# A change to a kernel

A Trainium2 kernel in raw Bass. Each change is traced through the code before it is run; then its result is given, and at the end why.

## The inputs

From the reference program:

~~~python
kernel_name = 'mk_xattn_seq_d4_seqx_r8_5ddb6a'
~~~

The reference program's inputs, by name, type and shape:

~~~text
x: float32 [16, 128, 256]
ctx_2048: float32 [16, 128, 256]
mask_BxS2_ik0: int32 [16, 128]
mask_1x1xSxS2_fc1: float32 [1, 1, 128, 128]
mask_Bx1xSxS2_ff1: float32 [16, 1, 128, 128]
L0_xattn_Wq: float32 [128, 128]
L0_xattn_Wk: float32 [128, 128]
L0_xattn_Wv: float32 [128, 128]
L0_xattn_Wo: float32 [128, 128]
L0_xattn_ln_q_g: float32 [128]
L0_xattn_ln_q_b: float32 [128]
L0_xattn_ln_kv_g: float32 [128]
L0_xattn_ln_kv_b: float32 [128]
L0_xattn_ffn_ln_g: float32 [128]
L0_xattn_ffn_ln_b: float32 [128]
L0_xattn_W1: float32 [128, 256]
L0_xattn_b1: float32 [256]
L0_xattn_W2: float32 [256, 128]
L0_xattn_b2: float32 [128]
L1_xattn_q_w: float32 [256, 256]
L1_xattn_q_b: float32 [256]
L1_xattn_kv_w: float32 [256, 512]
L1_xattn_kv_b: float32 [512]
L1_xattn_out_w: float32 [256, 256]
L1_xattn_out_b: float32 [256]
L1_xattn_postnorm_w: float32 [256]
L1_xattn_mlp_w1: float32 [256, 1024]
L1_xattn_mlp_b1: float32 [1024]
L1_xattn_mlp_w2: float32 [1024, 256]
L1_xattn_mlp_b2: float32 [256]
L2_xattn_ln1_scale: float32 [256]
L2_xattn_ln1_offset: float32 [256]
L2_xattn_wq1: float32 [256, 2048]
L2_xattn_bq1: float32 [2048]
L2_xattn_wk1: float32 [256, 2048]
L2_xattn_bk1: float32 [2048]
L2_xattn_wv1: float32 [256, 2048]
L2_xattn_bv1: float32 [2048]
L2_xattn_wo1: float32 [2048, 256]
L2_xattn_bo1: float32 [256]
L2_xattn_bias_k1: float32 [1, 1, 16, 128]
L2_xattn_bias_v1: float32 [1, 1, 16, 128]
L2_xattn_ln2_scale: float32 [256]
L2_xattn_ln2_offset: float32 [256]
L2_xattn_wq2: float32 [256, 2048]
L2_xattn_bq2: float32 [2048]
L2_xattn_wk2: float32 [256, 2048]
L2_xattn_bk2: float32 [2048]
L2_xattn_wv2: float32 [256, 2048]
L2_xattn_bv2: float32 [2048]
L2_xattn_wo2: float32 [2048, 256]
L2_xattn_bo2: float32 [256]
L2_xattn_bias_k2: float32 [1, 1, 16, 128]
L2_xattn_bias_v2: float32 [1, 1, 16, 128]
L2_xattn_ln_mlp_scale: float32 [256]
L2_xattn_ln_mlp_offset: float32 [256]
L2_xattn_w_fc1: float32 [256, 1024]
L2_xattn_b_fc1: float32 [1024]
L2_xattn_w_fc2: float32 [1024, 256]
L2_xattn_b_fc2: float32 [256]
L3_xattn_ln1_s: float32 [256]
L3_xattn_ln1_b: float32 [256]
L3_xattn_w_qkv: float32 [256, 768]
L3_xattn_b_qkv: float32 [768]
L3_xattn_w_ao: float32 [256, 256]
L3_xattn_b_ao: float32 [256]
L3_xattn_ln2_s: float32 [256]
L3_xattn_ln2_b: float32 [256]
L3_xattn_w_q: float32 [256, 256]
L3_xattn_b_q: float32 [256]
L3_xattn_w_kv: float32 [256, 512]
L3_xattn_b_kv: float32 [512]
L3_xattn_w_co: float32 [256, 256]
L3_xattn_b_co: float32 [256]
L3_xattn_ln3_s: float32 [256]
L3_xattn_ln3_b: float32 [256]
L3_xattn_w1: float32 [256, 1024]
L3_xattn_b1: float32 [1024]
L3_xattn_w2: float32 [1024, 256]
L3_xattn_b2: float32 [256]
~~~

## The kernel

This version passes the check below. Parts that the changes do not touch are left out, as marked.

~~~python
from contextlib import ExitStack
import numpy as np
import concourse.bass as bass
from concourse import mybir
F32 = mybir.dt.float32
F32R = mybir.dt.float32r
BF16 = mybir.dt.bfloat16
I32 = mybir.dt.int32
ALU = mybir.AluOpType
ACT = mybir.ActivationFunctionType
AX = mybir.AxisListType.X
P = 128
B = 16
D = 256
S = 128
H = 16
BANK = 512
SLOT = 32
# ... lines 19 to 24 stand in the diff
    ("l2_bo1", 2),
    ("l2_ln2_g", 2), ("l2_ln2_b", 2), ("l2_bq2", 16), ("l2_bk2", 16), ("l2_bias_k2", 16), ("l2_bias_v2", 16),
    ("l2_bo2", 2),
    ("l2_lnm_g", 2), ("l2_lnm_b", 2), ("l2_b1", 8),
    ("l3_ln1_g", 2), ("l3_ln1_b", 2), ("l3_q_b1", 2), ("l3_k_b1", 2), ("l3_v_b1", 2),
    ("l3_ln2_g", 2), ("l3_ln2_b", 2), ("l3_q_b2", 2), ("l3_k_b2", 2), ("l3_v_b2", 2),
    ("l3_ln3_g", 2), ("l3_ln3_b", 2), ("l3_b1", 8),
]
COL_AT = {}
# ... lines 34 to 41 stand in the diff
    def __init__(self, ap, full, free, jobs):
        self.ap, self.full, self.free, self.jobs = ap, full, free, jobs
    def nth(self, step, job):
        return step * self.jobs + job + 1
class Step:
    def __init__(self, i, k, per):
        self.i, self.k, self.per = i, k, per
        self.n = i * per + k
# ... lines 50 to 79 left out
def clear_semaphores(nc, sems):
    for s in sems:
        nc.gpsimd.sem_clear(s)
    nc.all_engine_barrier()
def load_constants(c):
    nc = c.nc
    loaded, made, shapes_loaded = (c.lasting(n) for n in ("constants_loaded", "constants_made", "shapes_loaded"))
    with nc.Block() as block:
        @block.sync
        def _(sync):
            sync.dma_start(c.shapes[:, :], c.dram["shapes"]).then_inc(shapes_loaded, 16)
            sync.dma_start(c.cols[:, :], c.dram["cols"]).then_inc(loaded, 16)
            sync.dma_start(c.rows[:, :], c.dram["rows"].rearrange("(a n) -> a n", a=1).to_broadcast([P, N_ROWS]))\
                .then_inc(loaded, 16)
            mine = [n for n in WEIGHTS_01 if n.startswith("l0")]
            for name in mine:
                sync.dma_start(c.w[name][:, :, :], c.dram[name]).then_inc(loaded, 16)
            sync.dma_start(c.pos[:, :, :], c.dram["pos"]).then_inc(loaded, 16)
            sync.wait_ge(loaded, 16 * (3 + len(mine)))
        @block.gpsimd
        def _(pool):
            pool.memset(c.ident[:, :], 0.0).then_inc(made, 1)
# ... lines 102 to 115 left out
def load_weights(sync, c, names, loaded):
    for name in names:
        sync.dma_start(c.w[name][:, :, :], c.dram[name]).then_inc(loaded, 16)
def inverse_root(pool, c, chain, at, value, out, eps, n):
    small = c.epsilons[:, 0 if eps == 1e-5 else 1:1 if eps == 1e-5 else 2].unsqueeze(1).to_broadcast([P, n, 1])
    pool.tensor_tensor(out=out, in0=value, in1=small, op=ALU.add).then_inc(chain, 1)
    pool.wait_ge(chain, at + 1)
    return pool.tensor_tensor(out=out, in0=out, in1=c.minus_half[:, 0:n].unsqueeze(2), op=ALU.pow)
def product(pe, out, left, right, start, stop):
    for n, (a, b) in enumerate(((0, 0), (1, 0), (0, 1))):
        last = pe.matmul(out, left[a], right[b], start=(start and n == 0), stop=(stop and n == 2))
    return last
def upper_half(ap):
    return ap.bitcast(BF16)[:, 1::2]
# ... lines 130 to 135 left out
def norm_transposed(c, name, gamma, beta, add=None, ahead_of=None):
    nc = c.nc
    with ExitStack() as ctx:
        def sb(n, shape, dt=F32):
            return ctx.enter_context(nc.sbuf_tensor(f"{name}_{n}", shape, dt))
        sems = []
        def sem(n):
            sems.append(ctx.enter_context(nc.semaphore(f"{name}_{n}")))
            return sems[-1]
        staged = sb("staged", [P, 2, 2, S])
        stats = sb("stats", [P, 2, 6])
        mean_var = sb("mean_var", [P, 2, 2])
        rstd = sb("rstd", [P, 2, 1])
        xn = sb("xn", [P, 2, D])
        psum = [ctx.enter_context(nc.psum_tensor(f"{name}_psum{i}", [P, BANK], F32)) for i in range(4)]
        added = [Bank(psum[i], sem(f"added_full{i}"), sem(f"added_free{i}"), 1) for i in range(2)]
        turned = [Bank(psum[2 + i], sem(f"turned_full{i}"), sem(f"turned_free{i}"), 1) for i in range(2)]
        acc_staged = sem("acc_staged")
        stats_done = sem("stats_done")
        var_done = sem("var_done")
        rstd_done = sem("rstd_done")
        pool_chain = sem("pool_chain")
        xn_done = sem("xn_done")
# ... lines 159 to 173 left out
        block = ctx.enter_context(nc.Block())
        def turn(s):
            return s.i + s.k // 2 + 1
        @block.sync
        def _(sync):
            for bank in added + turned:
                sync.sem_inc(bank.free, 1)
            if ahead_of:
                sync.dma_start(value_rows[:, :, :], c.dram[f"l2_rows{ahead_of}"].rearrange("(a v) n -> a v n", a=1)
                               .to_broadcast([P, 2, H * P])).then_inc(rows_loaded, 16)
                sync.dma_start(wq_T[:, :, :], c.dram[f"l2_wq_T{ahead_of}"]).then_inc(wq_loaded, 16)
# ... lines 185 to 273 left out
            def split(parts, full, done):
                high, low = (part[:, :, :, :].rearrange("p t b s -> p (t b s)") for part in parts)
                dve.tensor_copy(high, full).then_inc(done, 1)
                dve.wait_ge(done, 1)
                dve.tensor_tensor(out=low, in0=full, in1=high.bitcast(F32), op=ALU.subtract).then_inc(done, 1)
# ... lines 279 to 305 left out
def mlp(c, name, w1, b1, w2, func, width, hidden, finish, load_ahead=None):
# ... lines 307 to 311 left out
    with ExitStack() as ctx:
        def sb(n, shape, dt=F32):
            return ctx.enter_context(nc.sbuf_tensor(f"{name}_{n}", shape, dt))
        sems = []
        def sem(n):
            sems.append(ctx.enter_context(nc.semaphore(f"{name}_{n}")))
            return sems[-1]
# ... lines 319 to 321 left out
        psum = [ctx.enter_context(nc.psum_tensor(f"{name}_psum{i}", [P, BANK], F32)) for i in range(8)]
# ... lines 323 to 329 left out
        block = ctx.enter_context(nc.Block())
# ... lines 331 to 346 left out
        def _(pool):
            if not channels:
                with pool.Fori(0, B) as b:
                    pool.tensor_tensor(out=c.x[:, b, :], in0=c.x[:, b, :], in1=c.row(finish), op=ALU.add)\
                        .then_inc(bias_added, 1)
# ... lines 352 to 432 left out
        self.scale = scale
# ... lines 434 to 442 left out
LAYER0 = Narrow("l0", 1, 256, 256, 8, 8.0 ** -0.5, 1, 3, 6, """
    stream0 tail1 stream1 tail2 stream2 score0 stream3 begin0 score1 stream4 score2 score3 tail3 score4
    score5 tail4 begin1 stream5 score6 stream6 score7 begin2 stream7 tail5 stream8 score8 tail6 stream9
    score9 stream10 score10 stream11 score11 score12 stream12 score13 stream13 score14 score15 parts end
    stream14 stream15 turn early0 stream16 early1 early2 blocks""")
# ... lines 448 to 458 left out
def narrow_attention(c, z):
    nc = c.nc
    l0, l1 = z is LAYER0, z is LAYER1
    masked = z.name.startswith("l3")
    cross = z is LAYER3_CROSS
    with ExitStack() as ctx:
        def sb(n, shape, dt=F32):
            return ctx.enter_context(nc.sbuf_tensor(f"{z.name}_{n}", shape, dt))
        sems = []
        def sem(n):
            sems.append(ctx.enter_context(nc.semaphore(f"{z.name}_{n}")))
            return sems[-1]
        QK = sb("QK", [P, 2, z.ct * (z.nq + z.nk)])
        QT = [QK[:, p, 0:z.ct * z.nq].rearrange("p (t q) -> p t q", t=z.ct) for p in range(2)]
        KT = [QK[:, p, z.ct * z.nq:].rearrange("p (t k) -> p t k", t=z.ct) for p in range(2)]
        split = l0 or l1
# ... lines 475 to 482 left out
        V = sb("V", [P, 2, z.kt, H, SLOT])
        neg_max_T = sb("neg_max_T", [P, 2, z.nq], BF16)
        width = z.ct * P
        neg_max = sb("neg_max", [P, z.qt, H])
        neg_max_bf = sb("neg_max_bf", [P, z.qt, P], BF16)
        PT = sb("PT", [P, 3, BANK])
        ctx_den = sb("ctx_den", [P, 4, z.nq])
        rden = sb("rden", [P, z.qt, H, 1])
        ctx_q = sb("ctx_q", [P, z.qt, H, z.dh])
        ctx_T = sb("ctx_T", [P, z.ct, z.nq])
        per = 4 if l0 else 2
        x_T = sb("x_T", [P, per, 4 * P])
        if l0:
            x_in = sb("x_in", [P, 2, 4, P])
# ... lines 497 to 499 left out
            x_in = sb("x_in", [P, 2, D])
# ... lines 501 to 506 left out
            stats = sb("stats", [P, 4, 6])
            mean_var = sb("mean_var", [P, 4, 2])
            rstd = sb("rstd", [P, 4, 1])
            xn = sb("xn", [P, 4, P])
        if l0 or l1:
            r = sb("r", [P, z.qt, width])
            rn = sb("rn", [P, z.qt, width])
            stats_b = sb("stats_b", [P, 2, 6])
            mean_var_b = sb("mean_var_b", [P, 2, 2])
            rstd_b = sb("rstd_b", [P, 2, 1])
# ... lines 517 to 528 left out
        banks = [ctx.enter_context(nc.psum_tensor(f"{z.name}_psum{i}", [P, BANK], F32)) for i in range(8)]
# ... lines 530 to 532 left out
        front = group(0, "front", 2, z.early_jobs + z.score_jobs + 1)
        turned = group(2, "turned", 2, z.turned_jobs)
# ... lines 535 to 544 left out
        set_up = sem("set_up")
        x_loaded = [sem(f"x_loaded{p}") for p in range(2)]
# ... lines 547 to 550 left out
        x_ready = sem("x_ready")
        stats_done = sem("stats_done")
        var_done = sem("var_done")
        rstd_done = sem("rstd_done")
        rstd_part = sem("rstd_part")
        xn_done = sem("xn_done")
# ... lines 557 to 560 left out
        low_ready = sem("low_ready")
# ... lines 562 to 564 left out
        probs_ready = sem("probs_ready")
        rden_done = sem("rden_done")
        stats_b_done = sem("stats_b_done")
        var_b_done = sem("var_b_done")
        rstd_b_part = sem("rstd_b_part")
        rstd_b_done = sem("rstd_b_done")
        rn_done = sem("rn_done")
        ctx.callback(clear_semaphores, nc, sems)
        block = ctx.enter_context(nc.Block())
# ... lines 574 to 578 left out
        def run(eng, stages):
            def period(early_step, score_step, stream_step, tail_step):
                for entry in z.schedule:
                    stage = entry.rstrip("0123456789")
                    step = {"begin": early_step, "early": early_step, "blocks": early_step,
                            "stream": stream_step, "tail": tail_step}.get(stage, score_step)
                    if stage in stages and step is not None:
                        stages[stage](step, int(entry[len(stage):] or 0))
            pipelined4(eng, B, per, period)
        N_JOB = z.early_jobs + z.score_jobs
        T, Q_JOB, K_JOB, V_JOBS = 0, (2 if l1 else 1), 1, ([3, 4] if l1 else [2])
        TURN = list(range(1, 1 + z.qt))
        CTX_T = z.qt + 1
        OUT = CTX_T + 1
# ... lines 593 to 708 left out
                    pool.tensor_tensor(out=x, in0=n, in1=c.pair("l0_q_g"), op=ALU.mult).then_inc(scaled, 1)
                    pool.wait_ge(scaled, b.n + 1)
                    pool.tensor_tensor(out=x, in0=x, in1=c.pair("l0_q_b"), op=ALU.add).then_inc(ln_done, 1)
# ... lines 712 to 741 left out
            def score(b, j):
                if masked:
                    bk, k = F(z.early_jobs + j)
                    pool.wait_ge(bk.free, bk.nth(b.n, k) + 1)
                    p = b.k % 2 if cross else 0
                    pool.tensor_tensor(out=by_head(s_biased[:, j % 2, :]), in0=by_head(s_masked[:, j % 2, :]),
                                       in1=all_heads(mask_add[:, p, 0, :]), op=ALU.add).then_inc(s_ready, 1)
            def tail(b, m):
                if TAIL and m == OUT:
                    pool.wait_ge(var_b_done, b.n + 1)
                    n = z.qt
                    inverse_root(pool, c, rstd_b_part, b.n, mean_var_b[:, 0:n, 1:2], rstd_b[:, 0:n, :],
                                 1e-5 if l0 else 1e-6, n).then_inc(rstd_b_done, 1)
# ... lines 755 to 855 left out
            def turn(b, _):
                bk, k = F(N_JOB)
                pe.wait_ge(max_done, b.times(3, 3))
                pe.wait_ge(bk.free, bk.nth(b.n, k))
                for q in range(z.qt):
                    last = pe.transpose(bk.ap[:, :].bitcast(BF16)[:, q * P:(q + 1) * P], neg_max_bf[:, q, :],
                                        c.ident_bf[:, :])
                last.then_inc(bk.full, 1)
# ... lines 864 to 1046 left out
        def _(dve):
# ... lines 1048 to 1098 left out
            def score(b, j):
# ... lines 1100 to 1126 left out
            def turn(b, _):
                bk, k = F(N_JOB)
                dve.wait_ge(bk.full, bk.nth(b.n, k))
                dve.tensor_copy(neg_max_T[:, b.k % 2, :], bk.ap[:, :].bitcast(BF16)[:, 0:z.nq]).then_inc(bk.free, 1)
            def shift(b, n):
# ... lines 1132 to 1135 left out
                if n >= 2:
                    dve.wait_ge(probs_ready, b.times(4, n - 1))
                dve.tensor_tensor(out=t_shifted[:, n % 2, :], in0=t_masked[:, n % 3, :], in1=bk.ap[:, :],
                                  op=ALU.add).then_inc(bk.free, 1)
            def stream(b, n):
                if masked:
                    if n < z.turned_jobs:
# ... lines 1143 to 1145 left out
                        dve.tensor_tensor(out=by_head(t_masked[:, n % 3, :]), in0=by_head(bk.ap[:, :]),
                                          in1=all_heads(mask_mul[:, p, 1, :]), op=ALU.mult).then_inc(bk.free, 1)
# ... lines 1148 to 1155 left out
            def tail(b, m):
                p = b.k % 2
                bk, k = K(m)
                if m in TURN:
                    q = m - TURN[0]
                    dve.wait_ge(bk.full, bk.nth(b.n, k))
                    slots = bk.ap[:, :].rearrange("p (h s) -> p h s", h=H)
                    dve.reciprocal(rden[:, q, :, :], slots[:, :, z.dh:z.dh + 1]).then_inc(rden_done, 1)
                    dve.wait_ge(rden_done, b.times(z.qt, q + 1))
                    dve.tensor_tensor(out=ctx_q[:, q, :, :], in0=slots[:, :, 0:z.dh],
                                      in1=rden[:, q, :, :].to_broadcast([P, H, z.dh]), op=ALU.mult).then_inc(bk.free, 1)
                elif m == OUT:
# ... lines 1168 to 1181 left out
                    if l0:
                        for q in range(z.qt):
                            last = dve.bn_stats(stats_b[:, q, :], r[:, q, :])
                        last.then_inc(stats_b_done, 1)
                        dve.wait_ge(stats_b_done, b.n + 1)
# ... lines 1187 to 1189 left out
                        last.then_inc(var_b_done, 1)
                        dve.wait_ge(rstd_b_done, b.n + 1)
# ... lines 1192 to 1195 left out
                    else:
                        dve.tensor_tensor_reduce(out=rn[:, 0, :], in0=r[:, 0, :], in1=r[:, 0, :], scale=1.0 / D,
                                                 scalar=0.0, op0=ALU.mult, op1=ALU.add,
                                                 accum_out=mean_var_b[:, 0, 1:2]).then_inc(var_b_done, 1)
                        dve.wait_ge(rstd_b_done, b.n + 1)
                        dve.tensor_scalar(out=rn[:, 0, :], in0=r[:, 0, :], scalar1=rstd_b[:, 0, :], scalar2=None,
# ... lines 1202 to 1207 stand in the diff
    T = G * S
    scale = float(P) ** -0.5
    steps = H * G
    with ExitStack() as ctx:
        def sb(n, shape, dt=F32):
            return ctx.enter_context(nc.sbuf_tensor(f"l2h{a}_{n}", shape, dt))
        sems = []
        def sem(n):
            sems.append(ctx.enter_context(nc.semaphore(f"l2h{a}_{n}")))
            return sems[-1]
# ... lines 1218 to 1220 left out
        V = sb("V", [P, 2, G, P + 1])
# ... lines 1222 to 1227 left out
        PT = sb("PT", [P, T])
        den = sb("den", [P, G])
        rden = sb("rden", [P, G])
        ctx_q = sb("ctx_q", [P, G, P])
        ctx_T = sb("ctx_T", [P, T])
# ... lines 1233 to 1235 left out
        banks = [ctx.enter_context(nc.psum_tensor(f"l2h{a}_psum{i}", [P, BANK], F32)) for i in range(8)]
        def bank(n, what, jobs):
            return Bank(banks[n], sem(f"{what}_full"), sem(f"{what}_free"), jobs)
# ... lines 1239 to 1246 left out
        set_up = sem("set_up")
# ... lines 1248 to 1251 left out
        low_ready = sem("low_ready")
        ctx_low_ready = sem("ctx_low_ready")
        probs_ready = sem("probs_ready")
        den_done = sem("den_done")
        ctx.callback(clear_semaphores, nc, sems)
        block = ctx.enter_context(nc.Block())
# ... lines 1258 to 1261 left out
        def _(sync):
# ... lines 1263 to 1265 left out
            def load(h, p):
                sync.dma_start(weights[:, p, :, :], c.dram[f"l2_heads{a}"][h].rearrange("w p n -> p w n"))\
                    .then_inc(weights_loaded[p], 16)
# ... lines 1269 to 1275 left out
        def _(pool):
            pool.memset(shift[:, :], 0.0).then_inc(set_up, 1)
            pool.memset(V[:, :, :, P:P + 1], 1.0).then_inc(set_up, 1)
# ... lines 1279 to 1301 left out
        def _(pe):
# ... lines 1303 to 1319 left out
            def values(s):
                g = s.k % G
                pe.wait_ge(v_bank.free, s.n + 1)
                for i in range(G):
                    for t in range(2):
                        last = pe.matmul(v_bank.ap[:, i * P:(i + 1) * P], c.ctx_T[:, t, g * G + i, :],
                                         front_w(s, 2)[:, t, :], start=(t == 0), stop=(t == 1))
                last.then_inc(v_bank.full, 1)
# ... lines 1328 to 1400 left out
        def _(act):
# ... lines 1402 to 1409 left out
            def q_or_k(s, which):
# ... lines 1411 to 1413 left out
                act.activation(dst, bk.ap[:, :], ACT.Identity, bias=vector(s, which),
                               scale=1.0).then_inc(bk.free, 1)
# ... lines 1416 to 1422 left out
            def context(s):
                act.wait_ge(pv_bank[0].full, pv_bank[0].nth(s.n, 1))
                act.activation(ctx_T_parts[0][:, :], pv_bank[0].ap[:, :], ACT.Identity, bias=vector(s, 3), scale=1.0)
                act.activation(ctx_T[:, :], pv_bank[0].ap[:, :], ACT.Identity, bias=vector(s, 3), scale=1.0)\
                    .then_inc(pv_bank[0].free, 1)
# ... lines 1428 to 1440 left out
        def _(dve):
            dve.wait_ge(set_up, 2)
            def values(s):
                dve.wait_ge(v_bank.full, s.n + 1)
                bias = c.value_bias[:, bass.ds(head(s) * P, P)].unsqueeze(1).to_broadcast([P, G, P])
                dve.tensor_tensor(out=V[:, s.k % 2, :, 0:P], in0=v_bank.ap[:, :].rearrange("p (i d) -> p i d", i=G),
                                  in1=bias, op=ALU.add).then_inc(v_bank.free, 1)
            def maxima(s):
# ... lines 1449 to 1459 left out
                dve.scalar_tensor_tensor(out=shift[:, G:2 * G], in0=max_all[:, :], scalar=-1.0, in1=shift[:, 0:G],
                                         op0=ALU.mult, op1=ALU.subtract).then_inc(max_done, 1)
# ... lines 1462 to 1471 left out
            def context(s):
                p = s.k % 2
                dve.wait_ge(extra_ready, s.n + 1)
                for j, bk in enumerate(pv_bank):
# ... lines 1476 to 1478 left out
                    dve.tensor_tensor(out=den[:, two].unsqueeze(2), in0=extra_prob[:, p, two].unsqueeze(2),
                                      in1=pv[:, :, P:P + 1], op=ALU.add).then_inc(den_done, 1)
                    dve.wait_ge(den_done, s.times(4, 2 * j + 1))
                    dve.reciprocal(rden[:, two], den[:, two]).then_inc(den_done, 1)
# ... lines 1483 to 1486 left out
            def output(s, t):
# ... lines 1488 to 1490 left out
                dve.tensor_tensor(out=acc, in0=acc, in1=o_bank[t].ap[:, :], op=ALU.add).then_inc(o_bank[t].free, 1)
# ... lines 1492 to 1503 left out
def build(nc, dram, out):
    c = Chip()
    c.nc, c.dram, c.out = nc, dram, out
    with ExitStack() as ctx:
        def sb(n, shape, dt=F32):
            return ctx.enter_context(nc.sbuf_tensor(n, shape, dt))
        c.x_flat = sb("x", [P, B * D])
        c.x = c.x_flat[:, :].rearrange("p (b d) -> p b d", b=B)
        c.nT_flat = sb("nT", [P, 2 * B * S])
        c.nT = c.nT_flat[:, :].rearrange("p (t b s) -> p t b s", t=2, b=B)
        c.acc_flat = sb("acc", [P, 2 * B * S])
        c.acc = c.acc_flat[:, :].rearrange("p (t b s) -> p t b s", t=2, b=B)
        c.cols = sb("cols", [P, N_COLS])
        c.rows = sb("rows", [P, N_ROWS])
        c.ident = sb("ident", [P, P])
# ... lines 1519 to 1530 left out
        c.select16 = c.select[:, 0:H]
        c.select4 = c.select[:, H:H + 4]
        def col(name, t):
            at, n = COL_AT[name]
# ... lines 1535 to 1546 stand in the diff
        c.l2_loaded = c.lasting("l2_loaded")
        c.l3_loaded = c.lasting("l3_weights_loaded")
        def load_layer2(sync):
            load_weights(sync, c, WEIGHTS_2, c.l2_loaded)
            for t in range(2):
                tile = dram["ctx_T"][:, t * P:(t + 1) * P, :].rearrange("b p s -> p b s")
                sync.dma_start(c.ctx_T[:, t, :, :], tile).then_inc(c.l2_loaded, 16)
        with ExitStack() as early:
            for name in WEIGHTS_01:
                c.w[name] = early.enter_context(nc.sbuf_tensor(name, list(WEIGHTS_01[name]), F32))
# ... lines 1557 to 1563 stand in the diff
                c.w[name] = ctx.enter_context(nc.sbuf_tensor(name, list(WEIGHTS_2[name]), F32, side="right"))
            c.ctx_T_flat = ctx.enter_context(nc.sbuf_tensor("ctx_T_all", [P, 2 * B * S], F32, side="right"))
            c.ctx_T = c.ctx_T_flat[:, :].rearrange("p (t b s) -> p t b s", t=2, b=B)
            mlp(c, "l1_mlp", c.w["l1_w1"], "l1_b1", c.w["l1_w2"], ACT.Gelu_apprx_tanh, D, FF, "l1_b2", load_layer2)
        with ExitStack() as late:
            with ExitStack() as two:
                shape = [P, 2, B, S]
# ... lines 1571 to 1573 left out
                c.value_bias = two.enter_context(nc.sbuf_tensor("value_bias", [P, H * P], F32))
                for a in (1, 2):
                    norm_transposed(c, f"l2_norm{a}", f"l2_ln{a}_g", f"l2_ln{a}_b",
                                    add="l2_bo1" if a == 2 else None, ahead_of=a)
# ... lines 1578 to 1593 left out
LAYER1_WEIGHTS = [name for name in WEIGHTS_01 if name.startswith("l1")]
# ... lines 1595 to 1600 left out
def positions():
    pos = np.arange(2 * P, dtype=np.float32)[:, None]
# ... lines 1603 to 1607 left out
def laid_out(i):
# ... lines 1609 to 1611 left out
    a["ctx_T"] = g["ctx_2048"].transpose(0, 2, 1)
    a["mask"] = g["mask_BxS2_ik0"]
    a["mask_T"] = g["mask_BxS2_ik0"].T
    m = g["mask_1x1xSxS2_fc1"][0, 0]
# ... lines 1616 to 1621 stand in the diff
    kv_b = g["L1_xattn_kv_b"].reshape(D, 2)
# ... lines 1623 to 1629 stand in the diff
        "l2_w1": g["L2_xattn_w_fc1"], "l2_w2": g["L2_xattn_w_fc2"],
        "l3_wq": qkv[:, 0:D], "l3_wk": qkv[:, D:2 * D], "l3_wv": qkv[:, 2 * D:], "l3_wao": g["L3_xattn_w_ao"],
        "l3_wqc": g["L3_xattn_w_q"], "l3_wkc": kvc[:, 0:D], "l3_wvc": kvc[:, D:], "l3_wco": g["L3_xattn_w_co"],
        "l3_w1": g["L3_xattn_w1"], "l3_w2": g["L3_xattn_w2"],
    }
# ... lines 1635 to 1640 stand in the diff
        "l1_b1": g["L1_xattn_mlp_b1"],
        "l2_lnm_g": g["L2_xattn_ln_mlp_scale"], "l2_lnm_b": g["L2_xattn_ln_mlp_offset"], "l2_b1": g["L2_xattn_b_fc1"],
        "l3_ln1_g": g["L3_xattn_ln1_s"], "l3_ln1_b": g["L3_xattn_ln1_b"],
        "l3_q_b1": b_qkv[0:D], "l3_k_b1": b_qkv[D:2 * D], "l3_v_b1": b_qkv[2 * D:],
# ... lines 1645 to 1648 left out
    for n in (1, 2):
        vec[f"l2_ln{n}_g"] = g[f"L2_xattn_ln{n}_scale"]
        vec[f"l2_ln{n}_b"] = g[f"L2_xattn_ln{n}_offset"]
        for v in ("bq", "bk", "bias_k", "bias_v", "bo"):
            vec[f"l2_{v}{n}"] = g[f"L2_xattn_{v}{n}"].reshape(-1)
        a[f"l2_wq_T{n}"] = g[f"L2_xattn_wq{n}"].reshape(D, H, P).transpose(2, 1, 0)
        a[f"l2_rows{n}"] = np.stack([g[f"L2_xattn_{v}{n}"].reshape(-1) for v in ("bv", "bias_v")])
        by_head = [g[f"L2_xattn_w{v}{n}"].reshape(2, P, H, P).transpose(2, 1, 0, 3).reshape(H, P, D) for v in "qkv"]
# ... lines 1657 to 1664 stand in the diff
    a["rows"] = np.concatenate([rows[name] for name in ROWS])
    pe = positions().reshape(2, P, P).transpose(1, 0, 2)
    a["pos"] = np.concatenate([pe, pe], 1)
    p, h = np.arange(P)[:, None], np.arange(H)[None, :]
# ... lines 1669 to 1672 left out
def kernel(**inputs):
# ... lines 1674 to 1677 left out
    dram = {k: nc.dram_tensor(f"in_{k}", v.shape, mybir.dt.from_np(v.dtype), kind="ExternalInput").ap()
# ... lines 1679 to 1683 left out
~~~

## The check

Each version is built for the chip and then run in the instruction-level simulator with its race detector on. The run must end, and the outputs must be finite and agree with the reference within bounds. A version can fail by a data race, a semaphore race, a deadlock, NaN or inf, wrong values, a read of memory that it has not written, or a refusal by the build. The simulator fills memory that was never written with NaN and refuses most reads of bytes that still belong to an earlier tile.

## Change 1, to the kernel above

~~~diff
--- before.py
+++ after.py
@@ -19,6 +19,7 @@
 FF = 1024
 NEG = -1.0e30
 COLUMNS = [
+    ("l0_q_g", 1), ("l0_q_b", 1), ("l0_kv_g", 1), ("l0_kv_b", 1),
     ("l0_ffn_g", 1), ("l0_ffn_b", 1), ("l0_b1", 2), ("l0_b2", 1),
     ("l1_q_b", 2), ("l1_k_b", 2), ("l1_v_b", 2), ("l1_post", 2), ("l1_b1", 8),
     ("l2_ln1_g", 2), ("l2_ln1_b", 2), ("l2_bq1", 16), ("l2_bk1", 16), ("l2_bias_k1", 16), ("l2_bias_v1", 16),
@@ -34,8 +35,8 @@
 for _name, _n in COLUMNS:
     COL_AT[_name] = (sum(n for _, n in COLUMNS[:len(COL_AT)]), _n)
 N_COLS = sum(n for _, n in COLUMNS)
-ROWS = ["l0_q_g", "l0_kv_g", "l0_q_b", "l0_kv_b", "l1_out_b", "l1_b2", "l2_b2", "l3_ao_b", "l3_co_b", "l3_b2"]
-ROW_LEN = {n: (S if n.startswith("l0") else D) for n in ROWS}
+ROWS = ["l1_out_b", "l1_b2", "l2_b2", "l3_ao_b", "l3_co_b", "l3_b2"]
+ROW_LEN = {n: D for n in ROWS}
 ROW_AT = {n: sum(ROW_LEN[m] for m in ROWS[:i]) for i, n in enumerate(ROWS)}
 N_ROWS = sum(ROW_LEN.values())
 class Bank:
@@ -1202,6 +1203,427 @@
                                           op0=ALU.mult).then_inc(rn_done, 1)
             run(dve, {"begin": begin, "early": early, "blocks": blocks, "score": score, "parts": parts,
                                           "turn": turn, "stream": stream, "tail": tail})
+class Ring:
+    def __init__(self, banks, full, free, order):
+        self.banks, self.full, self.free = banks, full, free
+        self.place = {job: n for n, job in enumerate(order)}
+    def __call__(self, *job):
+        n = self.place[job]
+        i = n % len(self.banks)
+        return self.banks[i], self.full[i], self.free[i], n // len(self.banks)
+class Plan:
+    def __init__(self, text, behind):
+        self.behind = behind
+        self.entries = []
+        for entry in text.split():
+            stage = entry.rstrip("0123456789")
+            self.entries.append((stage, int(entry[len(stage):] or 0)))
+        last = max(behind.values())
+        self.steps = [(stage, at - behind[stage], n) for at in range(B + last) for stage, n in self.entries
+                      if 0 <= at - behind[stage] < B]
+    def order(self, *stages):
+        return [step for step in self.steps if step[0] in stages]
+    def run(self, stages):
+        for stage, b, n in self.steps:
+            if stage in stages:
+                stages[stage](b, n)
+PLAN0 = Plan("""
+    begin0 score0 score1 late score2 stream0 context1 score3 stream1 tail1 score4 stream2 begin1 score5 stream3 tail2
+    early0 score6 stream4 score7 stream5 values0 tail3 score8 stream6 early1 score9 stream7 tail4 score10 stream8
+    early2 stage score11 stream9 values1 context0 begin2 score12 stream10 tail5 score13 stream11 augment score14
+    stream12 score15 stream13 values2 turn tail6 stream14 stream15
+    """, {"begin": 0, "early": 1, "stage": 1, "augment": 1, "score": 2, "turn": 2, "stream": 3, "values": 3,
+          "late": 4, "context": 4, "tail": 4})
+def attention0(c):
+    nc = c.nc
+    z = "l0"
+    plan = PLAN0
+    scale = 8.0 ** -0.5
+    ROWS_A_HEAD = 25
+    with ExitStack() as ctx:
+        def sb(n, shape, dt=F32):
+            return ctx.enter_context(nc.sbuf_tensor(f"{z}_{n}", shape, dt))
+        sems = []
+        def sem(n):
+            sems.append(ctx.enter_context(nc.semaphore(f"{z}_{n}")))
+            return sems[-1]
+        x_in = sb("x_in", [P, 2, 4, P])
+        stats = sb("stats", [P, 4, 6])
+        mean_var = sb("mean_var", [P, 4, 2])
+        rstd = sb("rstd", [P, 4, 1])
+        xn = sb("xn", [P, 4, P])
+        x_T = sb("x_T", [P, 4, 4 * P])
+        QK = sb("QK", [P, 2, 2, 256])
+        QK_parts = sb("QK_parts", [P, 2, 4, 256], F32R)
+        heads = sb("heads", [P, 3, 4, 2, 256], F32R)
+        V = sb("V", [P, 3, 2, H, SLOT])
+        neg_max = sb("neg_max", [P, 2, 2, H])
+        neg_max_T = sb("neg_max_T", [H, 2, 256], F32R)
+        PT = sb("PT", [P, 8, BANK])
+        ctx_den = sb("ctx_den", [P, 4, 256])
+        rden = sb("rden", [P, 2, H, 1])
+        ctx_q = sb("ctx_q", [P, 2, H, 8])
+        ctx_T = sb("ctx_T", [P, 256])
+        stats_b = sb("stats_b", [P, 2, 6])
+        mean_var_b = sb("mean_var_b", [P, 2, 2])
+        rstd_b = sb("rstd_b", [P, 2, 1])
+        rn = sb("rn", [P, 2, P])
+        bounce = nc.dram_tensor(f"{z}_bounce", (2, 4, 3, 32, 512), F32).ap()
+        banks = [ctx.enter_context(nc.psum_tensor(f"{z}_psum{i}", [P, BANK], F32)) for i in range(8)]
+        def ring(at, n, what, *stages):
+            return Ring(banks[at:at + n], [sem(f"{what}{i}_full") for i in range(n)],
+                        [sem(f"{what}{i}_free") for i in range(n)], plan.order(*stages))
+        front = ring(0, 2, "front", "early", "score", "turn")
+        turned = ring(2, 2, "turned", "stream")
+        back = ring(6, 2, "back", "tail")
+        context_free = [sem(f"context{i}_free") for i in range(2)]
+        set_up = sem("set_up")
+        x_loaded = [sem(f"x_loaded{p}") for p in range(2)]
+        x_ready = sem("x_ready")
+        stats_done = sem("stats_done")
+        var_done = sem("var_done")
+        rstd_part = sem("rstd_part")
+        rstd_done = sem("rstd_done")
+        xn_done = sem("xn_done")
+        low_ready = sem("low_ready")
+        staged = sem("staged")
+        heads_loaded = [sem(f"heads_loaded{p}") for p in range(2)]
+        max_loaded = [sem(f"max_loaded{p}") for p in range(2)]
+        probs_ready = sem("probs_ready")
+        values_done = sem("values_done")
+        rden_done = sem("rden_done")
+        stats_b_done = sem("stats_b_done")
+        var_b_done = sem("var_b_done")
+        rstd_b_part = sem("rstd_b_part")
+        rstd_b_done = sem("rstd_b_done")
+        ctx.callback(clear_semaphores, nc, sems)
+        block = ctx.enter_context(nc.Block())
+        T, QK_JOB, V_JOB = ("early", 0), ("early", 1), ("early", 2)
+        TURN, CTX_T, OUT, STATS, RN = (1, 2), 3, 4, 5, 6
+        def of_front(b, job):
+            return front(job[0], b, job[1])
+        def head_rows(j, n=ROWS_A_HEAD):
+            return slice(j * 32, j * 32 + n)
+        @block.sync
+        def _(sync):
+            def load(b):
+                p = b % 2
+                sync.dma_start(x_in[:, p, 0:2, :], c.dram["x_T"][b].rearrange("(t p) s -> p t s", p=P))\
+                    .then_inc(x_loaded[p], 16)
+                sync.dma_start(x_in[:, p, 2:4, :], c.dram["ctx_T"][b].rearrange("(t p) s -> p t s", p=P))\
+                    .then_inc(x_loaded[p], 16)
+            for b in range(2):
+                load(b)
+            load_weights(sync, c, LAYER1_WEIGHTS, c.l1_loaded)
+            def begin(b, part):
+                if part == 2 and b + 2 < B:
+                    sync.wait_ge(xn_done, b + 1)
+                    load(b + 2)
+            def stage(b, _):
+                p = b % 2
+                _, _, free, k = of_front(b, QK_JOB)
+                sync.wait_ge(free, k + 1)
+                sync.wait_ge(low_ready, b + 1)
+                if b >= 2:
+                    sync.wait_ge(heads_loaded[p], 64 * (b // 2))
+                for part, at, kinds in ((0, 0, (1, 2)), (1, 0, (0,)), (1, 256, (2,)), (2, 0, (1,)), (2, 256, (3,))):
+                    width = 256 * len(kinds)
+                    sync.dma_start(bounce[p, :, part, :, at:at + width],
+                                   QK_parts[:, p, kinds[0]:kinds[0] + len(kinds), :].bitcast(F32)).then_inc(staged, 16)
+            def augment(b, _):
+                p = b % 2
+                if b == 0:
+                    sync.wait_ge(set_up, 3)
+                sync.wait_ge(staged, 80 * (b + 1))
+                if b >= 3:
+                    _, full, _, k = turned("stream", b - 3, 15)
+                    sync.wait_ge(full, k + 1)
+                for j in range(4):
+                    sync.dma_start(heads[j * 32:j * 32 + 24, b % 3, :, :, :].bitcast(F32),
+                                   bounce[p, j].rearrange("w (d g) (k n) -> (w d) g k n", g=4, k=2))\
+                        .then_inc(heads_loaded[p], 16)
+            def turn(b, _):
+                p = b % 2
+                _, _, free, k = front("turn", b, 0)
+                sync.wait_ge(free, k + 1)
+                for j in range(4):
+                    sync.dma_start(heads[j * 32 + 24:j * 32 + 25, b % 3, :, 0, :].bitcast(F32),
+                                   neg_max_T[j * 4:j * 4 + 4, p, :].bitcast(F32)).then_inc(max_loaded[p], 16)
+            plan.run({"begin": begin, "stage": stage, "augment": augment, "turn": turn})
+        @block.gpsimd
+        def _(pool):
+            pool.memset(V[:, :, :, :, :], 0.0).then_inc(set_up, 1)
+            pool.memset(heads[:, :, :, :, :].bitcast(F32), 1.0).then_inc(set_up, 1)
+            pool.wait_ge(set_up, 2)
+            pool.memset(V[:, :, :, :, 8:9], 1.0).then_inc(set_up, 1)
+            def begin(b, part):
+                p = b % 2
+                if part == 0:
+                    pool.wait_ge(x_loaded[p], 32 * (b // 2 + 1))
+                    pool.tensor_tensor(out=x_in[:, p, :, :], in0=x_in[:, p, :, :], in1=c.pos[:, :, :], op=ALU.add)\
+                        .then_inc(x_ready, 1)
+                if part == 1:
+                    pool.wait_ge(var_done, b + 1)
+                    inverse_root(pool, c, rstd_part, b, mean_var[:, :, 1:2], rstd[:, :, :], 1e-5, 4)\
+                        .then_inc(rstd_done, 1)
+                if part == 2:
+                    pool.wait_ge(rstd_done, b + 1)
+                    if b >= 1:
+                        _, full, _, k = of_front(b - 1, T)
+                        pool.wait_ge(full, k + 1)
+                    for t in range(4):
+                        last = pool.tensor_scalar(out=xn[:, t, :], in0=x_in[:, p, t, :], scalar1=mean_var[:, t, 0:1],
+                                                  scalar2=rstd[:, t, :], op0=ALU.subtract, op1=ALU.mult)
+                    last.then_inc(xn_done, 1)
+            def early(b, job):
+                p = b % 2
+                if job == 1:
+                    _, _, free, k = of_front(b, QK_JOB)
+                    pool.wait_ge(free, k + 1)
+                    pool.tensor_tensor(out=QK_parts[:, p, 0::3, :], in0=QK[:, p, :, :],
+                                       in1=QK_parts[:, p, 1:3, :].bitcast(F32), op=ALU.subtract).then_inc(low_ready, 1)
+            def tail(b, m):
+                if m == STATS:
+                    pool.wait_ge(var_b_done, b + 1)
+                    inverse_root(pool, c, rstd_b_part, b, mean_var_b[:, :, 1:2], rstd_b[:, :, :], 1e-5, 2)\
+                        .then_inc(rstd_b_done, 1)
+            plan.run({"begin": begin, "early": early, "tail": tail})
+        @block.tensor
+        def _(pe):
+            pe.wait_ge(set_up, 3)
+            def early(b, job):
+                bank, full, free, k = front("early", b, job)
+                x = x_T[:, b % 4, :]
+                if job == 0:
+                    pe.wait_ge(xn_done, b + 1)
+                    if k:
+                        pe.wait_ge(free, k)
+                    for t in range(4):
+                        last = pe.transpose(bank[:, t * P:(t + 1) * P], xn[:, t, :], c.ident[:, :])
+                elif job == 1:
+                    _, _, x_free, x_k = of_front(b, T)
+                    pe.wait_ge(x_free, x_k + 1)
+                    if k:
+                        pe.wait_ge(free, k)
+                    pe.matmul(bank[:, 0:256], c.w["l0_wq"][:, 0, :], x[:, 0:256], start=True, stop=True)
+                    last = pe.matmul(bank[:, 256:512], c.w["l0_wk"][:, 0, :], x[:, 256:512], start=True, stop=True)
+                else:
+                    if k:
+                        pe.wait_ge(free, k)
+                    for t in range(2):
+                        last = pe.matmul(bank[:, t * P:(t + 1) * P], x[:, (2 + t) * P:(3 + t) * P],
+                                         c.w["l0_wv"][:, 0, :], start=True, stop=True)
+                last.then_inc(full, 1)
+            def score(b, s):
+                q, pair, j = s // 8, s % 8 // 4, s % 4
+                bank, full, free, k = front("score", b, s)
+                if s == 0:
+                    pe.wait_ge(heads_loaded[b % 2], 64 * (b // 2 + 1))
+                if k:
+                    pe.wait_ge(free, k)
+                for i in range(2):
+                    g = pair * 2 + i
+                    last = pe.matmul(bank[:, i * 256:(i + 1) * 256],
+                                     upper_half(heads[head_rows(j, 8), b % 3, g, 0, q * P:(q + 1) * P]),
+                                     upper_half(heads[head_rows(j, 8), b % 3, g, 1, :]), start=True, stop=True)
+                last.then_inc(full, 1)
+            def turn(b, _):
+                bank, full, free, k = front("turn", b, 0)
+                for s in (14, 15):
+                    _, _, max_free, max_k = front("score", b, s)
+                    pe.wait_ge(max_free, max_k + 1)
+                if k:
+                    pe.wait_ge(free, k)
+                for q in range(2):
+                    last = pe.transpose(bank[0:H, q * P:(q + 1) * P], neg_max[:, b % 2, q, :], c.ident[:, :])
+                last.then_inc(full, 1)
+            def stream(b, n):
+                g, j = n // 4, n % 4
+                bank, full, _, _ = turned("stream", b, n)
+                if n == 0:
+                    pe.wait_ge(max_loaded[b % 2], 64 * (b // 2 + 1))
+                if 16 * b + n >= 2:
+                    pe.wait_ge(probs_ready, 16 * b + n - 1)
+                for t in range(2):
+                    last = pe.matmul(bank[:, t * 256:(t + 1) * 256], heads[head_rows(j), b % 3, g, 1, t * P:(t + 1) * P],
+                                     heads[head_rows(j), b % 3, g, 0, :], start=True, stop=True)
+                last.then_inc(full, 1)
+            def values(b, g):
+                bank, at = banks[4 + g // 2], g % 2 * 256
+                if g == 0:
+                    _, _, v_free, v_k = of_front(b, V_JOB)
+                    pe.wait_ge(v_free, v_k + 1)
+                if g % 2 == 0 and b:
+                    pe.wait_ge(context_free[g // 2], b)
+                pe.wait_ge(probs_ready, b * 16 + 4 * g + 4)
+                for t in range(2):
+                    for j in range(4):
+                        last = pe.matmul(bank[j * SLOT:(j + 1) * SLOT, at:at + 256], V[:, b % 3, t, j * 4 + g, :],
+                                         PT[:, (4 * g + j) % 8, t * 256:(t + 1) * 256], start=(t == 0), stop=(t == 1))
+                last.then_inc(values_done, 1)
+            def late(b, _):
+                values(b, 3)
+            def tail(b, m):
+                bank, full, free, k = back("tail", b, m)
+                if m == TURN[0]:
+                    for i in range(2):
+                        pe.wait_ge(context_free[i], b + 1)
+                if m == CTX_T:
+                    for q in TURN:
+                        _, _, q_free, q_k = back("tail", b, q)
+                        pe.wait_ge(q_free, q_k + 1)
+                if m in (OUT, STATS, RN):
+                    _, _, before, before_k = back("tail", b, m - 1)
+                    pe.wait_ge(before, before_k + 1)
+                if k:
+                    pe.wait_ge(free, k)
+                if m in TURN:
+                    q = m - TURN[0]
+                    for g in range(4):
+                        last = pe.transpose(bank[:, g * P:(g + 1) * P], ctx_den[:, g, q * P:(q + 1) * P], c.ident[:, :])
+                elif m == CTX_T:
+                    for q in range(2):
+                        last = pe.transpose(bank[:, q * P:(q + 1) * P], ctx_q[:, q, :, :].rearrange("p h d -> p (h d)"),
+                                            c.ident[:, :])
+                elif m == OUT:
+                    last = pe.matmul(bank[:, 0:256], c.w["l0_wo"][:, 0, :], ctx_T[:, :], start=True, stop=True)
+                elif m == STATS:
+                    for q in range(2):
+                        last = pe.transpose(bank[:, q * P:(q + 1) * P],
+                                            c.acc_flat[:, b * 256 + q * P:b * 256 + (q + 1) * P], c.ident[:, :])
+                else:
+                    for q in range(2):
+                        last = pe.transpose(bank[:, q * P:(q + 1) * P], rn[:, q, :], c.ident[:, :])
+                last.then_inc(full, 1)
+            plan.run({"early": early, "score": score, "turn": turn, "stream": stream, "values": values, "late": late,
+                      "tail": tail})
+        @block.scalar
+        def _(act):
+            def early(b, job):
+                p = b % 2
+                bank, full, free, k = front("early", b, job)
+                if job == 0:
+                    act.wait_ge(full, k + 1)
+                    if b >= 4:
+                        _, _, out_free, out_k = back("tail", b - 4, OUT)
+                        act.wait_ge(out_free, out_k + 1)
+                    act.activation(x_T[:, b % 4, 0:256], bank[:, 0:256], ACT.Identity,
+                                   bias=c.col("l0_q_b", 0), scale=c.col("l0_q_g", 0))
+                    act.activation(x_T[:, b % 4, 256:512], bank[:, 256:512], ACT.Identity,
+                                   bias=c.col("l0_kv_b", 0), scale=c.col("l0_kv_g", 0)).then_inc(free, 1)
+                if job == 1:
+                    act.wait_ge(full, k + 1)
+                    if b >= 2:
+                        act.wait_ge(staged, 80 * (b - 1))
+                    both = bank[:, :].rearrange("p (w n) -> p w n", w=2)
+                    act.activation(QK_parts[:, p, 1:3, :], both, ACT.Copy)
+                    act.activation(QK[:, p, :, :], both, ACT.Copy).then_inc(free, 1)
+            def turn(b, _):
+                p = b % 2
+                bank, full, free, k = front("turn", b, 0)
+                act.wait_ge(full, k + 1)
+                if b >= 2:
+                    act.wait_ge(max_loaded[p], 64 * (b // 2))
+                act.activation(neg_max_T[:, p, :], bank[0:H, 0:256], ACT.Copy).then_inc(free, 1)
+            def stream(b, n):
+                g = n // 4
+                bank, full, _, k = turned("stream", b, n)
+                act.wait_ge(full, k + 1)
+                if b * 4 + g >= 2:
+                    act.wait_ge(values_done, b * 4 + g - 1)
+                act.activation(PT[:, n % 8, :], bank[:, :], ACT.Exp, scale=scale).then_inc(probs_ready, 1)
+            def context(b, i):
+                act.wait_ge(values_done, 4 * b + 2 * i + 2)
+                if b:
+                    for q in TURN:
+                        _, q_full, _, q_k = back("tail", b - 1, q)
+                        act.wait_ge(q_full, q_k + 1)
+                act.activation(ctx_den[:, 2 * i:2 * i + 2, :].rearrange("p g q -> p (g q)"), banks[4 + i][:, :],
+                               ACT.Copy).then_inc(context_free[i], 1)
+            def tail(b, m):
+                bank, full, free, k = back("tail", b, m)
+                if m == CTX_T:
+                    act.wait_ge(full, k + 1)
+                    if b:
+                        _, out_full, _, out_k = back("tail", b - 1, OUT)
+                        act.wait_ge(out_full, out_k + 1)
+                    act.activation(ctx_T[:, :], bank[:, 0:256], ACT.Copy).then_inc(free, 1)
+                if m == RN:
+                    act.wait_ge(full, k + 1)
+                    act.activation(c.nT_flat[:, b * 256:(b + 1) * 256], bank[:, 0:256], ACT.Identity,
+                                   bias=c.col("l0_ffn_b", 0), scale=c.col("l0_ffn_g", 0)).then_inc(free, 1)
+            plan.run({"early": early, "turn": turn, "stream": stream, "context": context, "tail": tail})
+        @block.vector
+        def _(dve):
+            dve.wait_ge(set_up, 3)
+            def begin(b, part):
+                p = b % 2
+                if part == 1:
+                    dve.wait_ge(x_ready, b + 1)
+                    for t in range(4):
+                        last = dve.bn_stats(stats[:, t, :], x_in[:, p, t, :])
+                    last.then_inc(stats_done, 1)
+                    dve.wait_ge(stats_done, b + 1)
+                    if b:
+                        dve.wait_ge(xn_done, b)
+                    for t in range(4):
+                        last = dve.bn_aggr(mean_var[:, t, :], stats[:, t, :])
+                    last.then_inc(var_done, 1)
+            def early(b, job):
+                bank, full, free, k = front("early", b, job)
+                if job == 2:
+                    dve.wait_ge(full, k + 1)
+                    if b >= 3:
+                        dve.wait_ge(values_done, 4 * (b - 2))
+                    for t in range(2):
+                        last = dve.tensor_copy(V[:, b % 3, t, :, 0:8],
+                                               bank[:, t * P:(t + 1) * P].rearrange("p (h d) -> p h d", h=H))
+                    last.then_inc(free, 1)
+            def score(b, s):
+                q, pair, j = s // 8, s % 8 // 4, s % 4
+                bank, full, free, k = front("score", b, s)
+                dve.wait_ge(full, k + 1)
+                h = j * 4 + pair * 2
+                dve.tensor_reduce(neg_max[:, b % 2, q, h:h + 2], bank[:, :].rearrange("p (h k) -> p h k", h=2), AX,
+                                  ALU.max, negate=True).then_inc(free, 1)
+            def tail(b, m):
+                bank, full, free, k = back("tail", b, m)
+                if m in TURN:
+                    q = m - TURN[0]
+                    dve.wait_ge(full, k + 1)
+                    slots = bank[:, :].rearrange("p (h s) -> p h s", h=H)
+                    dve.reciprocal(rden[:, q, :, :], slots[:, :, 8:9]).then_inc(rden_done, 1)
+                    dve.wait_ge(rden_done, 2 * b + q + 1)
+                    if b:
+                        _, turned_full, _, turned_k = back("tail", b - 1, CTX_T)
+                        dve.wait_ge(turned_full, turned_k + 1)
+                    dve.tensor_tensor(out=ctx_q[:, q, :, :], in0=slots[:, :, 0:8],
+                                      in1=rden[:, q, :, :].to_broadcast([P, H, 8]), op=ALU.mult).then_inc(free, 1)
+                elif m == OUT:
+                    dve.wait_ge(full, k + 1)
+                    dve.tensor_tensor(out=c.acc_flat[:, b * 256:(b + 1) * 256], in0=x_T[:, b % 4, 0:256],
+                                      in1=bank[:, 0:256], op=ALU.add).then_inc(free, 1)
+                elif m == STATS:
+                    dve.wait_ge(full, k + 1)
+                    for q in range(2):
+                        last = dve.bn_stats(stats_b[:, q, :], bank[:, q * P:(q + 1) * P])
+                    last.then_inc(stats_b_done, 1)
+                    dve.wait_ge(stats_b_done, b + 1)
+                    for q in range(2):
+                        last = dve.bn_aggr(mean_var_b[:, q, :], stats_b[:, q, :])
+                    last.then_inc(var_b_done, 1)
+                elif m == RN:
+                    bank, full, free, k = back("tail", b, STATS)
+                    dve.wait_ge(rstd_b_done, b + 1)
+                    if b:
+                        _, rn_full, _, rn_k = back("tail", b - 1, RN)
+                        dve.wait_ge(rn_full, rn_k + 1)
+                    for q in range(2):
+                        last = dve.tensor_scalar(out=rn[:, q, :], in0=bank[:, q * P:(q + 1) * P],
+                                                 scalar1=mean_var_b[:, q, 0:1], scalar2=rstd_b[:, q, :],
+                                                 op0=ALU.subtract, op1=ALU.mult)
+                    last.then_inc(free, 1)
+            plan.run({"begin": begin, "early": early, "score": score, "tail": tail})
 def wide_heads(c, a):
     nc = c.nc
     G = 4
@@ -1535,12 +1957,9 @@
             return c.cols[:, at + t:at + t + 1]
         def row(name):
             return c.rows[:, ROW_AT[name]:ROW_AT[name] + ROW_LEN[name]]
-        def pair(name):
-            return c.rows[:, ROW_AT[name]:ROW_AT[name] + 2 * S].rearrange("p (s c) -> p s c", s=2).unsqueeze(2)\
-                .to_broadcast([P, 2, 2, S])
         def head_mask(dim):
             return c.shapes[:, 0:H] if dim == 8 else c.shapes[:, H:2 * H]
-        c.col, c.row, c.pair, c.head_mask = col, row, pair, head_mask
+        c.col, c.row, c.head_mask = col, row, head_mask
         c.w = {}
         c.lasting = lambda n: ctx.enter_context(nc.semaphore(n))
         c.l1_loaded = c.lasting("l1_weights_loaded")
@@ -1557,7 +1976,7 @@
             with nc.sbuf_tensor("pos", [P, 4, P], F32) as pos:
                 c.pos = pos
                 load_constants(c)
-                narrow_attention(c, LAYER0)
+                attention0(c)
             mlp(c, "l0_mlp", c.w["l0_w1"], "l0_b1", c.w["l0_w2"], ACT.Gelu, P, 2 * P, "channels")
             narrow_attention(c, LAYER1)
             for name in WEIGHTS_2:
@@ -1616,6 +2035,8 @@
     a["self_mask"] = np.stack([m, m.T])
     m = g["mask_Bx1xSxS2_ff1"][:, 0]
     a["cross_mask"] = np.stack([m, m.transpose(0, 2, 1)], 1)
+    def by_dim(w):
+        return w.reshape(P, 4, 4, 8).transpose(0, 1, 3, 2).reshape(P, P)
     def tiles(w):
         return w.reshape(-1, P, w.shape[1]).transpose(1, 0, 2)
     kv_w = g["L1_xattn_kv_w"].reshape(D, D, 2)
@@ -1623,7 +2044,8 @@
     qkv, kvc = g["L3_xattn_w_qkv"], g["L3_xattn_w_kv"]
     b_qkv, b_kvc = g["L3_xattn_b_qkv"], g["L3_xattn_b_kv"]
     w = {
-        "l0_wq": g["L0_xattn_Wq"], "l0_wk": g["L0_xattn_Wk"], "l0_wv": g["L0_xattn_Wv"], "l0_wo": g["L0_xattn_Wo"],
+        "l0_wq": by_dim(g["L0_xattn_Wq"]), "l0_wk": by_dim(g["L0_xattn_Wk"]), "l0_wv": g["L0_xattn_Wv"],
+        "l0_wo": g["L0_xattn_Wo"].reshape(4, 4, 8, P).transpose(1, 0, 2, 3).reshape(P, P),
         "l0_w1": g["L0_xattn_W1"], "l0_w2": g["L0_xattn_W2"],
         "l1_wq": g["L1_xattn_q_w"], "l1_wk": kv_w[:, :, 0], "l1_wv": kv_w[:, :, 1], "l1_wo": g["L1_xattn_out_w"],
         "l1_w1": g["L1_xattn_mlp_w1"], "l1_w2": g["L1_xattn_mlp_w2"],
@@ -1635,6 +2057,8 @@
     for name, x in w.items():
         a[name] = tiles(x)
     vec = {
+        "l0_q_g": g["L0_xattn_ln_q_g"], "l0_q_b": g["L0_xattn_ln_q_b"],
+        "l0_kv_g": g["L0_xattn_ln_kv_g"], "l0_kv_b": g["L0_xattn_ln_kv_b"],
         "l0_ffn_g": g["L0_xattn_ffn_ln_g"], "l0_ffn_b": g["L0_xattn_ffn_ln_b"], "l0_b1": g["L0_xattn_b1"],
         "l0_b2": g["L0_xattn_b2"],
         "l1_q_b": g["L1_xattn_q_b"], "l1_k_b": kv_b[:, 0], "l1_v_b": kv_b[:, 1], "l1_post": g["L1_xattn_postnorm_w"],
@@ -1657,8 +2081,6 @@
         a[f"l2_heads{n}"] = np.stack(by_head + [g[f"L2_xattn_wo{n}"].reshape(H, P, D)], 1)
     a["cols"] = np.concatenate([vec[name].reshape(n, P) for name, n in COLUMNS]).T
     rows = {
-        "l0_q_g": g["L0_xattn_ln_q_g"], "l0_kv_g": g["L0_xattn_ln_kv_g"],
-        "l0_q_b": g["L0_xattn_ln_q_b"], "l0_kv_b": g["L0_xattn_ln_kv_b"],
         "l1_out_b": g["L1_xattn_out_b"], "l1_b2": g["L1_xattn_mlp_b2"], "l2_b2": g["L2_xattn_b_fc2"],
         "l3_ao_b": g["L3_xattn_b_ao"], "l3_co_b": g["L3_xattn_b_co"], "l3_b2": g["L3_xattn_b2"],
     }
~~~

### Trace

1. The hunks in order.
 - COLUMNS gains four one-column entries and ROWS loses the four l0 rows, so ROW_LEN is D throughout.
 - Ring, Plan, PLAN0 and `attention0` are added: SBUF buffers, a DRAM `bounce`, 8 PSUM banks (front 0-1, turned 2-3, context 4-5, back 6-7) and new semaphores.
 - `pair` is removed, and `attention0(c)` replaces `narrow_attention(c, LAYER0)`.
 - On the host, `by_dim` permutes wq and wk, Wo rows are permuted, and vec and rows are edited.

2. Host names. `vec` supplies l0_q_g, l0_q_b, l0_kv_g and l0_kv_b, each of 128 values, for `reshape(n, P)` with n=1. `rows` holds exactly the six names of ROWS. The remaining `c.pair("l0_q_g")` sits in `narrow_attention` for l0, which is no longer called there. These close.

3. Permutation. Heads are h = j*4+g. `reshape(P,4,4,8).transpose(0,1,3,2)` gives column j*32+d*4+g. The bounce row within block j is d*4+g, and `"w (d g) (k n) -> (w d) g k n"` puts partition w*8+d, free g,k,n into `heads[j*32 : j*32+24, b%3]`. Is the `(w d)` group mergeable? The w stride is 32*512=16384, and the d stride is 4*512=2048, count 8; 8*2048=16384. It merges to 24 partitions.

4. Parts. `QK_parts[:, p, 1:3]` holds rounded q and k; `0::3` on four entries gives 0 and 3, the low q and low k. Bounce part 0 is (1,2) = q high, k high; part 1 is q low (0), k high (2); part 2 is q high (1), k low (3). The dot product over 24 rows is the three-term product. Row 24 is 1.0 on the k side from the memset and neg_max on the q side. The source `bounce[p, :, part, :, at:at+width]` has dims 4,32,width against 128 partitions by kinds by 256. For one kind these are (4,32,256) and (128,1,256); element counts agree and the flat order agrees. The shapes differ in form, though: can `dma_start` accept [4,32,512] against [128,2,256]? `load_constants` uses equal shapes. The neg_max copy is likewise [1,4,256] from [4,256]: destination `heads[j*32+24:j*32+25, b%3, :, 0, :]` against `neg_max_T[j*4:j*4+4, p, :]`. Both have 1024 elements in order g,n. The printed lines do not show a shape rule; this stays a risk of the build.

5. Set-up. Pool clears V, fills heads with 1.0, waits 2, then writes the ones column; set_up reaches 3. Tensor and vector wait 3; sync waits 3 at `augment` b=0. Scalar writes neither V nor heads. The memset is written through `.bitcast(F32)` and read as F32R by matmul; the DMAs are also F32 bytes. Would an F32R rounding check refuse such operands? The q and k highs are written by ACT with F32R output, lows by pool with F32R output, neg_max_T by ACT with F32R. The DMA path carries those bytes as F32 on both sides; bytes are exact. The constant 1.0 is exact.

6. PSUM layout of values: `bank[j*SLOT:(j+1)*SLOT, at:at+256]`, start=(t==0), order t outer, j inner. Four j groups occupy different quadrants. The Trainium skill's PSUM page makes the zero region the bank times the written quadrants. Group g=0 at column 0 finishes before g=1 at 256 begins; g=1's start clears bits, not data. This closes. The operands are fp32 V with K=128, M=32.

7. Score matmuls: `heads[head_rows(j,8)]` starts at partition j*32, K=8, M=128, N=256. Partition j=3 starts at 96, so each j is a row tile. Adjacent scores s, s+1 have different j and alternate front banks; both matmuls of one score share j. A bank's previous user is waited on through `free`. Stream is similar: K=25 at row j, bank alternating, ordered by `probs_ready`. No two row tiles meet in one bank.

8. Ring order. The front ring holds early, score and turn in plan order, shared by all engines. PE waits `free >= k` where k counts earlier uses of that bank; each use has one increment: early0 and early1 by ACT, early2 and scores by DVE, turn by ACT. In one period there are 3+16+1=20 uses, even. Could two consumers increment one free out of order? A use is issued only after the previous use's free, so counts are serial.

9. Turned ring has no free: PE waits `probs_ready >= 16b+n-1` before stream n; bank (16b+n)%2's previous user is n-2, whose exp is count 16b+n-1. This closes. PT slot n%8: exp at G=4b+g waits values_done G-1, so values through group G-2 are done, and slots repeat at G-2. This closes.

10. values_done order. Within a period: context1, values0, values1, context0, values2; `late` is values3 of the previous batch at the next period's start. PE runs late(b) after score1 of the next period, before context1. The count for context(b,1) is 4b+4: reached by late(b). context0 waits 4b+2. Exp for the next batch's group 0, G=4(b+1), waits values_done 4b+3 and 0..3 of stream; late precedes stream0 on PE. Group 1 waits 4b+4, met by late. This closes, with no cycle.

11. ACT order: context(b,0) is after stream9 and values1 in PE. values1 needs probs_ready 16b+8; exp 7 precedes. values(b,2) follows stream11 and stream12, needs 16b+12. PE stream13 is before values2 and needs probs 16b+12; available. Bank reuse: values(b,0) waits context_free[0] ≥ b, from context(b-1,0). Does context1's wait on TURN full of b-1 hold? context(b,·) waits TURN of b-1. TURN(b) runs in the period at late's lag, 4: tail1 of batch b after context1 of b. context(b+1,0), lag 4!, though: context0 and context1 share lag 4, values lag 3.

12. Correction to step 11: with lag 4 for context0 and 3 for values, period t runs stream and values of batch t-3, but context0 there names batch t-4. context0(b) therefore runs in period b+4 after context1(b). In that period PE issues values(b+1,0) after stream5, needing context_free[0] ≥ b+1, i.e. context0(b), placed after ACT's stream9. 

13. Is there a cycle? Take the first period with lag-4 work, at=4, b=0. The text orders `context1 score3 stream1 tail1 score4 stream2 ... values1 context0`. PE at tail(0,1) runs `for i in range(2): pe.wait_ge(context_free[i], b + 1)`, so both counts must be at least 1. ACT's queue there is context(0,1), stream(1,0), stream(1,1), stream(1,2), …, stream(1,9), context(0,0). Only context(0,0) increments `context_free[0]`. ACT's stream(1,2) waits for `full` from PE's stream(1,2), which PE issues after tail(0,1). PE therefore waits on ACT's later entry, and ACT on PE's later entry. No other line increments `context_free[0]`.

14. Does anything rescue it? `Plan.steps` uses `at - behind[stage]` with stage stripped of digits, so context0 and context1 share `"context": 4`. `context(b, i)` uses b unaltered, and `late` remaps only values. In period 3 no context step qualifies, since 3-4 is negative. So context(0,0) has no earlier place, although values(0,0) and values(0,1) ran in period 3. The cycle stands on every schedule.

15. Earlier periods, briefly. `stage` and `augment` wait 80(b+1) in turn, so increments of `staged` cannot mix. xn is rewritten only after early 0 of b-1 is full, and x_in is reloaded after xn_done. neg_max parity two is reread only through turn(b), which waits the frees of scores 14 and 15. Front, turned and probs waits in periods 0-3 advance as in steps 8 and 9. No data race appears before period 4.

16. Forecast: the certain fault is the tail1/context0 cycle between PE and ACT in period 4, which stops the run. A build refusal over the DMA shapes of step 4 would come first if it exists, but nothing printed states it. Hang is the expected outcome.

Verdict before the run: it deadlocks (chance of passing: 4 in 100).

### Result

The version deadlocked.

~~~text
DeadlockException: Deadlock detected!
simulate(): machine quiescent with 15 timeline(s) still parked — deadlock:
  Core 0: PE waits for ACT, ACT waits for PE.
  The program has branches, so an instruction said to be still to come may never run.
  Core 0: PE is stuck at I-997 (EventSemaphore, just before kernel.py:1483): l0_context0_free (Sem118) is 0 and must be >= 1. ACT I-3774 (Activation, kerne
~~~

## Trying a fix

Steps 12 to 14 found this. PE stands in tail1 of batch 0 at `pe.wait_ge(context_free[i], b + 1)`: `l0_context0_free` is 0 and must be >= 1. ACT's only increment is context0, wrongly lagged by `"context": 4`; it belongs with lag 3, leaving context1 at 4.

~~~diff
--- before.py
+++ after.py
@@ -1229,10 +1229,10 @@
                 stages[stage](b, n)
 PLAN0 = Plan("""
-    begin0 score0 score1 late score2 stream0 context1 score3 stream1 tail1 score4 stream2 begin1 score5 stream3 tail2
+    begin0 score0 score1 late score2 stream0 rest score3 stream1 tail1 score4 stream2 begin1 score5 stream3 tail2
     early0 score6 stream4 score7 stream5 values0 tail3 score8 stream6 early1 score9 stream7 tail4 score10 stream8
     early2 stage score11 stream9 values1 context0 begin2 score12 stream10 tail5 score13 stream11 augment score14
     stream12 score15 stream13 values2 turn tail6 stream14 stream15
     """, {"begin": 0, "early": 1, "stage": 1, "augment": 1, "score": 2, "turn": 2, "stream": 3, "values": 3,
-          "late": 4, "context": 4, "tail": 4})
+          "context": 3, "late": 4, "rest": 4, "tail": 4})
 def attention0(c):
     nc = c.nc
@@ -1553,5 +1553,8 @@
                     act.activation(c.nT_flat[:, b * 256:(b + 1) * 256], bank[:, 0:256], ACT.Identity,
                                    bias=c.col("l0_ffn_b", 0), scale=c.col("l0_ffn_g", 0)).then_inc(free, 1)
-            plan.run({"early": early, "turn": turn, "stream": stream, "context": context, "tail": tail})
+            def rest(b, _):
+                context(b, 1)
+            plan.run({"early": early, "turn": turn, "stream": stream, "context": context, "rest": rest,
+                      "tail": tail})
         @block.vector
         def _(dve):
~~~

Context 0 of a batch now follows its stream 9 on ACT, after PE's values 0 and 1; context 1 follows late in the next period, before tail1. Both `context_free` counts then arrive in time. Bank reuse, `ctx_den` and the `PT` slots keep their waits, and no ring order contains a context step. The remaining risk is code first reached after the hang: the tail, its layout and the values of the output. Chance of passing: 82 in 100.

The patched version passed the check.

The pass confirms that giving context0 lag 3 ends the standstill, and it bears out the tail's layout and values in the simulator; the patched version was not run on a chip. It cures the fault: every wait stays, and context0 drains PSUM bank 4 in the period in which values0 and values1 of the same batch fill it. No part of the change is given up. The printed plan shows no other stage whose numbered entries need different lags.

## Why change 1 failed

The deciding rule is in the code: each engine executes its list from `Plan.run` in order, and a wait blocks what follows it. An increment therefore has to stand, on its own engine's list, ahead of every entry that depends on the wait for it. `Plan` keeps one lag for each stage name, so all numbered entries of one name serve the same batch in any one period.

Before the change, layer 0 ran through `narrow_attention` with the `LAYER0` schedule, which has no `context` entry, so no such lag existed. A chip would hang too, since the skill pages have engines with separate in-order instruction streams synchronised by semaphores (not run).

The trace in hindsight. Step 13 decided it, with step 14 excluding any earlier context(0,0). Step 13 lists the ACT queue with context(0,1) ahead of stream(1,0), while `PLAN0` has `stream0 context1`; the cycle does not depend on that order.

Step 10 is false where it ends "This closes, with no cycle"; steps 12 to 14 overturn it. Its wording "context0 waits 4b+2" is right, but context0 of batch b sits a period after its values.

Step 7 is false where it says that adjacent scores alternate front banks: an early job takes a place in the front ring between scores 5 and 6, 8 and 9, and 10 and 11, so each of those pairs shares a bank when the early job is present. Its conclusion holds through the wait on `free`.

Step 11 left its TURN question open; step 12 corrected the lag reading. Step 15 has `stage` wait for 80(b+1); only `augment` waits on `staged` in the sync queue, which is enough because stage(b+1) follows augment(b) there.

Step 4 calls `bounce[p, :, part, :, at:at+width]` the source, but it is the first argument of `dma_start`, the destination. Its doubt about DMA shapes is settled for the builder: the failing version built and reached simulation, and the patched version leaves those DMAs as they are. Step 5's question about float32r operands is settled likewise.

No second fault showed: the patched version passed, and its hunks move only context0; `rest` runs context1 where it stood before.

To carry over. When one table assigns pipeline lags by stage name, check each numbered entry of that stage separately: place its increment on the producing engine's list against the consumer's wait, in the first period where both appear.
